# A change to a kernel

A Trainium2 kernel in raw Bass. Each change is traced through the code before it is run; then its result is given, and at the end why.

## The inputs

From the reference program:

~~~python
kernel_name = 'mk_gnn_resnorm_d2_gnn_r8_73d3f7'
~~~

The reference program's inputs, by name, type and shape:

~~~text
x: float32 [6250, 128]
src: int32 [106250]
dst: int32 [106250]
edge_type_40: int32 [106250]
edge_weight: float32 [106250]
L0_gnn_rFeatures: float32 [40, 128]
L0_gnn_relation_weights: float32 [40, 128, 128]
L0_gnn_loop_weight: float32 [128, 128]
L1_gnn_W1: float32 [128, 128]
L1_gnn_W2: float32 [128, 128]
L1_gnn_b1: float32 [1, 128]
L1_gnn_b2: float32 [1, 128]
~~~

## The kernel

This version passes the check below. Parts that the changes do not touch are left out, as marked.

~~~python
from contextlib import ExitStack
import concourse.bass as bass
from concourse import mybir
ALU = mybir.AluOpType
ACT = mybir.ActivationFunctionType
AX_X = mybir.AxisListType.X
F32 = mybir.dt.float32
F32R = mybir.dt.float32r
BF16 = mybir.dt.bfloat16
I32 = mybir.dt.int32
P = 128
TILE_EDGES = P
GROUP_TILES = 4
GROUP_EDGES = GROUP_TILES * TILE_EDGES
ITER_GROUPS = 4
SLOTS = ITER_GROUPS * GROUP_TILES
WINDOW = 64
TILE_WINDOW = 12
ITER_WINDOW = 136
LAGS = (6, 5)
ADD_LAG = 8
# ... lines 22 to 25 left out
SPLIT_TILES = 7
NO_TYPE = 1 << 10
NO_NODE = 1 << 20
# ... lines 29 to 31 left out
BANK = 512
def at_least(eng, sem, count):
    if not isinstance(count, int) or count > 0:
        eng.wait_ge(sem, count)
def build(nc, x, src, dst, edge_type, edge_weight, r_features, r_weights, loop_weight,
          w1, w2, b1, b2, out):
    N, D = x.shape
    E = src.shape[0]
    R = r_weights.shape[0]
    assert D == P
    NODE_TILES = -(-N // P)
    LAST_ROWS = N - (NODE_TILES - 1) * P
    NP = NODE_TILES * P
    GROUPS = -(-E // (ITER_GROUPS * GROUP_EDGES)) * ITER_GROUPS
    ITERS = GROUPS // ITER_GROUPS
    GROUP_BLOCKS = -(-GROUPS // P)
    ACC_COLS = NP + ITER_WINDOW
    TILES = ITERS * SLOTS
    JOINT = R * TILE_WINDOW
    S_COLS = R * ITER_WINDOW
    DVE_ONEHOTS = tuple(k for k in range(SLOTS) if k not in ACT_ONEHOTS)
# ... lines 53 to 58 stand in the diff
    x1_rows = nc.dram_tensor("layer0_result", [N, D], F32, kind="Internal").ap()
    SPANS = 5
    with ExitStack() as ctx:
        def sb(name, shape, dt=F32):
            return ctx.enter_context(nc.sbuf_tensor(name, shape, dt))
        def sem(name):
            return ctx.enter_context(nc.semaphore(name))
# ... lines 66 to 68 left out
        zeros_wide = sb("zeros_wide", [P, S_COLS // 20])
        window_iota = sb("window_iota", [P, WINDOW])
        type_iota = sb("type_iota", [P, R])
        group_floor = sb("group_floor", [P, GROUP_BLOCKS])
        joint_iota = sb("joint_iota", [P, JOINT])
        relation_w = sb("relation_w", [P, R * D])
# ... lines 75 to 89 left out
        group_base = sb("group_base", [1, GROUPS], I32)
        tile_base = sb("tile_base", [1, ITERS, SLOTS], I32)
        tile_base_f = sb("tile_base_f", [1, ITERS, SLOTS])
        tile_offset_f = sb("tile_offset_f", [1, ITERS, SLOTS])
        tile_offset = sb("tile_offset", [1, ITERS, SLOTS], I32)
        offset_span = sb("offset_span", [1, 2])
        offset_over = sb("offset_over", [1, 2])
# ... lines 97 to 100 left out
        raw_src = [raw(0).bitcast(I32), raw(1).bitcast(I32)]
        raw_dst = [raw(2).bitcast(I32), raw(3).bitcast(I32)]
        raw_type = [raw(4).bitcast(I32), raw(5).bitcast(I32)]
        raw_weight = [raw(6), raw(7)]
        f_src = [raw(8), raw(9)]
        f_dst = [raw(10), raw(11)]
        f_type = [raw(12), raw(13)]
        f_local = [raw(14), raw(15)]
        f_joint = [raw(16), raw(17)]
        f_inside = [raw(18), raw(19)]
        f_tile_local = [raw(2), raw(3)]
        span = sb("span", [P, GROUP_BLOCKS, SPANS])
        span_over = sb("span_over", [P, GROUP_BLOCKS, SPANS])
        over_sum = sb("over_sum", [1, 3])
# ... lines 115 to 122 stand in the diff
        onehot = sb("onehot", [P, ITER_GROUPS, GROUP_TILES, WINDOW])
        dst_onehot = sb("dst_onehot", [P, ITER_GROUPS, GROUP_TILES, WINDOW], BF16)
# ... lines 125 to 131 stand in the diff
        product_t = sb("product_t", [P, P])
        type_mask = sb("type_mask", [P, R])
        small = sb("small", [P, 16])
        degree, degree_root, degree_norm = small[:, 0:1], small[:, 1:2], small[:, 2:3]
# ... lines 136 to 144 left out
        psum = ctx.enter_context(nc.psum_tensor("psum", [P, 8, BANK], F32))
        RING = 4
        SUM_BANK, NODE_BANK, COUNT_BANKS = 4, 6, (5, 7)
        node_bias = psum[:, NODE_BANK, 0:P]
        node_degree = psum[:, NODE_BANK, P:P + 1]
        node_proj = psum[:, NODE_BANK, 2 * P:3 * P]
# ... lines 151 to 156 stand in the diff
        consts_set = sem("consts_set")
        dve_prep = sem("dve_prep")
        floats_ready = sem("floats_ready")
        prep_transposed = sem("prep_transposed")
        prep_stored_act = sem("prep_stored_act")
        prep_stored_dve = sem("prep_stored_dve")
        over_ready = sem("over_ready")
        over_summed = sem("over_summed")
        general_set = sem("general_set")
        x_loaded = sem("x_loaded")
        x_high_ready = sem("x_high_ready")
        x_low_ready = sem("x_low_ready")
        parts_stored = sem("parts_stored")
        joint_ready_dve = sem("joint_ready_dve")
        joint_ready_act = sem("joint_ready_act")
        distance_ready = sem("distance_ready")
        tile_sums_ready = sem("tile_sums_ready")
        tile_added = sem("tile_added")
        sums_cleared = sem("sums_cleared")
        iter_products_part = sem("iter_products_part")
# ... lines 177 to 181 left out
        offsets_set = sem("offsets_set")
# ... lines 183 to 187 left out
        gather_done = [sem(f"gather_done{k}") for k in range(SLOTS)]
# ... lines 189 to 193 left out
        sums_added = sem("sums_added")
        gen_rel = sem("gen_rel")
        gen_eq = sem("gen_eq")
        gen_onehot_ready = sem("gen_onehot_ready")
# ... lines 198 to 203 stand in the diff
        degree_ready = sem("degree_ready")
        root_ready = sem("root_ready")
        norm_ready = sem("norm_ready")
        proj_ready = sem("proj_ready")
# ... lines 208 to 222 left out
        result_ready = sem("result_ready")
        x1_stored = sem("x1_stored")
        out_stored = sem("out_stored")
        def group_no(layer, i, q):
            return layer * GROUPS + i * ITER_GROUPS + q + 1
        def tile_no(layer, j):
            return layer * NODE_TILES + j + 1
        PREP = [(a, b) for a in range(6) for b in range(GROUP_BLOCKS)]
        prep_in = [f_joint, f_src, f_type, f_local, f_dst, raw_weight]
        prep_out = [e_joint, e_src, e_type, e_local, e_dst, e_weight]
        def fast_or_general(eng, engine, fast, slow):
            eng.wait_ge(general_set, 1)
            flag = engine.value_load(general[0:1, 0:1], min_val=0, max_val=1)
            with eng.If(flag < 1):
# ... lines 237 to 239 left out
        def tile_count(i, k):
            return i * SLOTS + k + 1
# ... lines 242 to 281 left out
        def _(sp):
            def load_edges():
                FULL = E // GROUP_EDGES
                for b in range(GROUP_BLOCKS):
                    g0, g1 = b * P, min((b + 1) * P, FULL)
                    for dram, tiles in ((dst, raw_dst), (src, raw_src), (edge_type, raw_type),
                                        (edge_weight, raw_weight)):
                        sp.dma_start(tiles[b][0:g1 - g0, :],
                                     dram[g0 * GROUP_EDGES:g1 * GROUP_EDGES].rearrange(
                                         "(g e) -> g e", e=GROUP_EDGES)).then_inc(edges_in, 16)
                rest = E - FULL * GROUP_EDGES
                for dram, tiles in ((dst, raw_dst), (src, raw_src), (edge_type, raw_type),
# ... lines 294 to 327 stand in the diff
                sink, stored = (x1_rows, x1_stored) if layer == 0 else (out, out_stored)
                if isinstance(j, int) and j == NODE_TILES - 1:
                    rows = slice(j * P, N)
                    n = LAST_ROWS
# ... lines 332 to 334 left out
                sp.dma_start(node_x[0:n, :], source[rows, :]).then_inc(node_loaded, 16)
                sp.wait_ge(result_ready, tile_no(layer, j))
                sp.dma_start(sink[rows, :], result[0:n, :]).then_inc(stored, 16)
            for layer in range(2):
                if layer == 1:
                    sp.wait_ge(x1_stored, 16 * NODE_TILES)
                node_tile(layer, 0)
                with sp.Fori(1, NODE_TILES - 1) as j:
                    node_tile(layer, j)
                node_tile(layer, NODE_TILES - 1)
            sp.wait_ge(out_stored, 16 * NODE_TILES)
        @block.gpsimd
        def _(pool):
            nc.gpsimd.memset(raw_dst[1], NO_NODE).then_inc(pad_set, 1)
            nc.gpsimd.memset(raw_src[1], 0).then_inc(pad_set, 1)
            nc.gpsimd.memset(raw_type[1], NO_TYPE).then_inc(pad_set, 1)
            nc.gpsimd.memset(raw_weight[1], 0.0).then_inc(pad_set, 1)
            nc.gpsimd.memset(tile_base[:, :, :], 0).then_inc(pad_set, 1)
            nc.gpsimd.memset(ones[:, :], 1.0).then_inc(consts_set, 1)
            nc.gpsimd.memset(identity[:, :], 0.0).then_inc(consts_set, 1)
            nc.gpsimd.memset(zeros[:, :], 0.0).then_inc(consts_set, 1)
            nc.gpsimd.iota(window_iota[:, :], pattern=[[1, WINDOW]], base=0, channel_multiplier=0,
                           allow_small_or_imprecise_dtypes=True).then_inc(consts_set, 1)
            nc.gpsimd.iota(type_iota[:, :], pattern=[[1, R]], base=0, channel_multiplier=0,
                           allow_small_or_imprecise_dtypes=True).then_inc(consts_set, 1)
            nc.gpsimd.iota(joint_iota[:, :], pattern=[[1, JOINT]], base=0, channel_multiplier=0,
                           allow_small_or_imprecise_dtypes=True).then_inc(consts_set, 1)
            nc.gpsimd.iota(group_floor[:, :], pattern=[[P // ITER_GROUPS * P, GROUP_BLOCKS]],
                           base=-P * (LAGS[1] - 1), channel_multiplier=P // ITER_GROUPS,
                           allow_small_or_imprecise_dtypes=True).then_inc(consts_set, 1)
# ... lines 365 to 370 stand in the diff
                for h in range(2):
                    pool.wait_ge(rows_ready, 2 * (layer * ITERS + i) + h + 1)
                    pool.nop(nofuse=True)
                    for k in range(h * SLOTS // 2, (h + 1) * SLOTS // 2):
                        nc.gpsimd.indirect_dma_start(
                            slots[:, k, :], None, rows,
                            bass.IndirectOffsetOnAxis(ap=gather_rows[:, k:k + 1], axis=0),
# ... lines 378 to 384 stand in the diff
                    iteration(layer, i)
        @block.scalar
        def _(act):
            FIRSTS = -(-E // TILE_EDGES)
            act.wait_ge(pad_set, 5)
# ... lines 390 to 408 stand in the diff
                else:
                    at_least(act, tile_sums_ready, TILES)
                    at_least(act, sums_ready, group_no(0, i, 2 * h + 1) - ITER_GROUPS)
                nc.scalar.copy(gather_rows[:, h * SLOTS // 2:(h + 1) * SLOTS // 2].rearrange(
                    "p (g q) -> p g q", q=GROUP_TILES),
                    e_src[:, bass.ds(i * ITER_GROUPS + 2 * h, 2), :]).then_inc(rows_ready, 1)
            def iteration0(i, s, j, last_j):
                for k in range(SLOTS):
# ... lines 417 to 420 left out
                    if k in CLEARS:
                        part = CLEARS[k]
                        at_least(act, iter_products_part, CLEAR_PARTS * (i - 2) + part + 1)
# ... lines 424 to 448 left out
            def copy_counts(done, j):
                at_least(act, counts_added, done)
                at_least(act, bias_ready, j)
                nc.scalar.copy(count_tile[:, :], counts[:, bass.ds(j * P, P)]).then_inc(count_tile_ready, 1)
# ... lines 453 to 478 left out
            fast_or_general(act, nc.scalar,
                            lambda: run_fast_pairs(act, LAGS[0], iteration0, node_tile0,
                                                   lambda: norm_sqrt(0, ITERS - 1 - LAGS[0])),
# ... lines 482 to 485 left out
        @block.vector
        def _(dve):
            steps = [0]
            def step(ins):
# ... lines 490 to 570 stand in the diff
                                         ALU.add))
# ... lines 572 to 582 stand in the diff
                    type_onehot[:, q, :, :], type_iota[:, None, :].to_broadcast([P, GROUP_TILES, R]),
                    kind[:, :, None].to_broadcast([P, GROUP_TILES, R]), ALU.is_equal
                ).then_inc(type_onehot_ready, 1)
            def make_dst_onehot(g, hot):
                local = e_local[:, bass.ds(g, 1), :].rearrange("p a q -> p (a q)")
                return nc.vector.tensor_tensor(
                    hot, window_iota[:, None, :].to_broadcast([P, GROUP_TILES, WINDOW]),
                    local[:, :, None].to_broadcast([P, GROUP_TILES, WINDOW]), ALU.is_equal)
            def make_weighted_onehot(i, q):
                g = i * ITER_GROUPS + q
                hot = onehot[:, q, :, :]
                at_least(dve, sums_ready, group_no(0, i, q) - ITER_GROUPS)
# ... lines 595 to 597 left out
                nc.vector.tensor_tensor(hot, hot, weight[:, :, None].to_broadcast([P, GROUP_TILES, WINDOW]),
                                        ALU.mult).then_inc(onehot_ready, 1)
# ... lines 600 to 603 left out
            def add_counts(i, q):
# ... lines 605 to 609 left out
                nc.vector.tensor_tensor(near, near, count_sums(q),
                                        ALU.add).then_inc(counts_added, 1)
            def add_sums(i, q):
# ... lines 613 to 617 left out
                nc.vector.tensor_tensor(near, near, psum[:, q, 0:WINDOW], ALU.add).then_inc(sums_added, 1)
# ... lines 619 to 623 left out
            def load_offsets(i, half):
                row = tile_offset[0:1, bass.ds(i, 1), half * SLOTS // 2:(half + 1) * SLOTS // 2]
                return nc.values_load_multi_w_load_instructions(row.rearrange("a i k -> a (i k)"), engines=(mybir.EngineType.DVE,),
                                            min_val=0, max_val=ITER_WINDOW - TILE_WINDOW,
                    skip_runtime_bounds_check_because="tile_offset is clamped to these bounds")[1]
            def add_tile(i, s, k, offset):
# ... lines 630 to 633 left out
                at_least(dve, tile_added, n - 1)
                near = sums[:, s, :].rearrange("p (r n) -> p r n", r=R)[:, :, bass.ds(offset, TILE_WINDOW)]
                tile_sums = psum[:, k % RING, 0:JOINT].rearrange("p (r n) -> p r n", r=R)
                nc.vector.tensor_tensor(near, near, tile_sums, ALU.add).then_inc(tile_added, 1)
            def add_iteration(i):
                base = load_base(i * ITER_GROUPS)
                dve.wait_ge(iter_products_part, CLEAR_PARTS * (i + 1))
                at_least(dve, iter_added, i)
                near = acc[:, bass.ds(base, ITER_WINDOW)]
                nc.vector.tensor_tensor(near, near, psum[:, SUM_BANK, 0:ITER_WINDOW],
# ... lines 644 to 660 stand in the diff
                    if k % GROUP_TILES == 3:
                        make_dst_onehot(g, dst_onehot[:, q, :, :]).then_inc(onehot_ready, 1)
                    if k == 10 and j is not None:
# ... lines 664 to 671 left out
                    if k >= ADD_LAG:
                        add_tile(i, s, k - ADD_LAG, offsets[k - ADD_LAG])
                    elif not first:
                        add_tile(i - 1, 1 - s, k + SLOTS - ADD_LAG, offsets[k])
# ... lines 676 to 682 left out
            def finish0():
                last = ITERS - 1
                offsets = load_offsets(last, 1)
# ... lines 686 to 695 left out
                dve.wait_ge(iter_added, ITERS)
            def make_messages(g, q):
                for k in range(GROUP_TILES):
# ... lines 699 to 701 left out
                    nc.vector.tensor_tensor(residual[:, :], gathered_parts[:, slot, 0, :].bitcast(F32),
                                            gathered_parts[:, slot, 1, :].bitcast(F32),
                                            ALU.add).then_inc(parts_summed, 1)
# ... lines 705 to 707 left out
                    for r in range(R):
# ... lines 709 to 718 left out
                        if r == 0:
                            ins = nc.vector.tensor_scalar(message, product, mask, None, ALU.mult)
                        else:
                            dve.wait_ge(message_step, n * R + r)
                            ins = nc.vector.scalar_tensor_tensor(message, product, mask, message,
                                                                 ALU.mult, ALU.add)
                        ins.then_inc(message_step, 1)
                dve.wait_ge(message_step, (g + 1) * GROUP_TILES * R)
# ... lines 727 to 730 left out
            def general_iteration(layer, i):
                this_iteration[0] = i
                for q in range(ITER_GROUPS):
# ... lines 734 to 741 left out
                    def window(w):
# ... lines 743 to 746 left out
                        else:
                            nc.vector.tensor_scalar(rel_dst[:, :], rel_dst[:, :], -float(WINDOW), None,
                                                    ALU.add).then_inc(gen_rel, 1)
# ... lines 750 to 761 left out
                        if layer == 0:
                            nc.vector.tensor_scalar(rel_dst[:, :], rel_dst[:, :], 0.0, None,
                                                    ALU.add).then_inc(gen_onehot_ready, 1)
                        else:
                            weight = e_weight[:, bass.ds(g, 1), :].rearrange("p a q -> p (a q)")
                            nc.vector.tensor_tensor(hot, hot,
                                                    weight[:, :, None].to_broadcast([P, GROUP_TILES, WINDOW]),
                                                    ALU.mult).then_inc(gen_onehot_ready, 1)
# ... lines 770 to 774 left out
                        nc.vector.tensor_tensor(near, near, psum[:, 0, 0:WINDOW], ALU.add).then_inc(gen_added, 1)
# ... lines 776 to 796 left out
            def norm_eps(layer, j):
                dve.wait_ge(mean_var_ready, tile_no(layer, j))
                nc.vector.tensor_scalar(var_eps, mean_var[:, 1:2], LN_EPS, None, ALU.add).then_inc(var_eps_ready, 1)
# ... lines 800 to 802 left out
            def norm_result(layer, j):
                dve.wait_ge(rstd_ready, tile_no(layer, j))
                at_least(dve, x1_stored if layer == 0 else out_stored, 16 * j)
                nc.vector.tensor_scalar(result[:, :], residual[:, :], mean_var[:, 0:1], rstd,
                                        ALU.subtract, ALU.mult).then_inc(result_ready, 1)
# ... lines 808 to 811 left out
            def take_bias(j):
# ... lines 813 to 815 left out
                nc.vector.tensor_tensor(agg_t[:, :], cols, node_bias, ALU.add).then_inc(agg_ready, 1)
# ... lines 817 to 823 left out
            def add_residual(j):
                dve.wait_ge(activated_ready, j + 1)
                dve.wait_ge(node_loaded, 16 * (j + 1))
                nc.vector.tensor_tensor(residual[:, :], activated[:, :], node_x[:, :],
                                        ALU.add).then_inc(residual_ready, 1)
# ... lines 829 to 833 left out
            def node_tile1(j):
# ... lines 835 to 839 left out
                nc.vector.tensor_tensor(product_t[:, :], cols, node_bias,
                                        ALU.mult).then_inc(agg_ready, 1)
# ... lines 842 to 849 left out
                nc.vector.scalar_tensor_tensor(residual[:, :], activated[:, :], inv_length, node_x[:, :],
                                               ALU.mult, ALU.add).then_inc(residual_ready, 1)
                layer_norm(1, j)
            def finish1():
                for q in range(ITER_GROUPS):
                    add_sums(ITERS - 1, q)
                dve.wait_ge(sums_added, GROUPS)
# ... lines 857 to 863 left out
        def _(pe):
            pe.wait_ge(consts_set, 8)
            pe.wait_ge(floats_ready, 1)
            for n, (a, b) in enumerate(PREP):
                at_least(pe, prep_stored_dve if n % 2 else prep_stored_act, (n - 8) // 2 + 1)
                for q in range(GROUP_TILES):
                    ins = nc.tensor.transpose(psum[:, n % 8, q * P:(q + 1) * P],
                                              prep_in[a][b][:, q * P:(q + 1) * P], identity[:, :])
                ins.then_inc(prep_transposed, 1)
            pe.wait_ge(over_ready, 1)
            pe.wait_ge(prep_stored_act, len(PREP) // 2)
            pe.wait_ge(prep_stored_dve, len(PREP) // 2)
# ... lines 876 to 882 stand in the diff
                for k in range(GROUP_TILES):
                    slots_ready(k0 + k)
                    ins = nc.tensor.matmul(psum[:, bank, 0:WINDOW], gathered[:, k0 + k, :], hot[:, k, :],
                                           start=(k == 0), stop=(k == GROUP_TILES - 1))
                return ins
            def group_counts(q):
                for k in range(GROUP_TILES):
                    ins = nc.tensor.matmul(count_sums(q),
                                           type_onehot[:, q, k, :], dst_onehot[:, q, k, :],
                                           start=(k == 0), stop=(k == GROUP_TILES - 1))
                return ins
            def iteration(i):
                for q in range(ITER_GROUPS):
                    pe.wait_ge(onehot_ready, group_no(1, i, q))
                    at_least(pe, sums_added, group_no(0, i, q) - ITER_GROUPS)
                    group_sums(q * GROUP_TILES, onehot[:, q, :, :],
                               lambda k: pe.wait_ge(gather_done[k], 16 * (ITERS + i + 1))).then_inc(sums_ready, 1)
            def relations(i, s, r0, r1):
                for r in range(r0, r1):
                    ins = nc.tensor.matmul(psum[:, SUM_BANK, 0:ITER_WINDOW], relation_w[:, r * D:(r + 1) * D],
                                           sums[:, s, r * ITER_WINDOW:(r + 1) * ITER_WINDOW],
                                           start=(r == 0), stop=(r == R - 1))
                    if (r + 1) % (R // CLEAR_PARTS) == 0:
# ... lines 906 to 911 stand in the diff
                        bias_products(j)
                    if j is not None and k == 6:
                        loop_product(j)
# ... lines 915 to 919 left out
                    at_least(pe, tile_added, tile_count(i, k) - RING)
                    for part in range(2):
                        ins = nc.tensor.matmul(psum[:, k % RING, 0:JOINT], gathered_parts[:, k, part, :],
                                               joint_onehot[:, k % ADD_LAG, :], start=(part == 0),
                                               stop=(part == 1))
                    ins.then_inc(tile_sums_ready, 1)
# ... lines 926 to 930 left out
                    if not first and k in RELATIONS_BEHIND:
                        if relation == 0:
                            pe.wait_ge(tile_added, i * SLOTS)
# ... lines 934 to 936 left out
            def finish0():
                pe.wait_ge(tile_added, TILES)
                pe.wait_ge(iter_added, ITERS - 1)
                relations(ITERS - 1, 1, 0, R)
            def messages(i, q):
                for k in range(GROUP_TILES):
# ... lines 943 to 947 left out
                    for c in range(CHUNKS):
                        at_least(pe, message_step, n * R + (c - 1) * CHUNK_RELATIONS)
                        nc.tensor.matmul(psum[:, c % 2, :], agg_t[:, :], relation_w[:, c * BANK:(c + 1) * BANK],
# ... lines 951 to 956 stand in the diff
                        pe.wait_ge(gather_done[k], 16 * (layer * ITERS + i + 1))
                    if layer == 0:
                        messages(i, q)
                    def window(w):
                        n = (layer * GROUPS + g) * WINDOWS + w
                        pe.wait_ge(gen_onehot_ready, n + 1)
                        at_least(pe, gen_added, n)
                        for k in range(GROUP_TILES):
                            ins = nc.tensor.matmul(psum[:, 0, 0:WINDOW], gathered[:, q * GROUP_TILES + k, :],
                                                   onehot[:, 0, k, :], start=(k == 0),
                                                   stop=(k == GROUP_TILES - 1))
                        if layer == 0:
                            ins = group_counts(0)
                        ins.then_inc(gen_sum_ready, 1)
# ... lines 971 to 976 left out
                    if layer == 0 and q % 2:
                        nc.tensor.matmul(psum[:, 2, 0:WINDOW], gathered[:, q * GROUP_TILES, :],
                                         onehot[:, 0, 0, :], start=True, stop=True).then_inc(tile_sums_ready, SLOTS // 2)
# ... lines 980 to 993 left out
            def node_tile1(j):
                n = tile_no(1, j)
                pe.wait_ge(node_loaded, 16 * n)
                pe.wait_ge(activated_ready, NODE_TILES)
# ... lines 998 to 1028 left out
~~~

## The check

Each version is built for the chip and then run in the instruction-level simulator with its race detector on. The run must end, and the outputs must be finite and agree with the reference within bounds. A version can fail by a data race, a semaphore race, a deadlock, NaN or inf, wrong values, a read of memory that it has not written, or a refusal by the build. The simulator fills memory that was never written with NaN and refuses most reads of bytes that still belong to an earlier tile.

## Change 1, to the kernel above

~~~diff
--- before.py
+++ after.py
@@ -53,6 +53,8 @@
     WINDOWS = -(-N // WINDOW)
     CHUNKS = R * D // BANK
     CHUNK_RELATIONS = BANK // D
+    SPLIT_STEPS = NODE_TILES // SPLIT_TILES
+    assert 2 * SPLIT_TILES <= SLOTS
     assert JOINT <= BANK and sum(RELATIONS_BEHIND.values()) == R and R % CLEAR_PARTS == 0
     assert GROUPS == -(-E // GROUP_EDGES) and GROUP_BLOCKS == 2 and NODE_TILES % SPLIT_TILES == 0
     x_split = nc.dram_tensor("x_split", [N, 2 * D], F32, kind="Internal").ap()
@@ -115,8 +117,8 @@
         general = sb("general", [1, 1], I32)
         gathered_parts = sb("gathered_parts", [P, SLOTS, 2, D], F32R)
         gathered = sb("gathered", [P, SLOTS, D])
-        x_in = gathered[:, 0:SPLIT_TILES, :]
-        x_parts = gathered_parts[:, 0:SPLIT_TILES, :, :]
+        x_in = [gathered[:, b * SPLIT_TILES:(b + 1) * SPLIT_TILES, :] for b in range(2)]
+        x_parts = [gathered_parts[:, b * SPLIT_TILES:(b + 1) * SPLIT_TILES, :, :] for b in range(2)]
         joint_onehot = sb("joint_onehot", [P, ADD_LAG, JOINT], F32R)
         distance = sb("distance", [P, JOINT])
         gather_rows = sb("gather_rows", [P, SLOTS], I32)
@@ -125,7 +127,8 @@
         type_onehot = sb("type_onehot", [P, ITER_GROUPS, GROUP_TILES, R], BF16)
         rel_dst = sb("rel_dst", [P, GROUP_TILES])
         acc = sb("acc", [P, ACC_COLS])
-        counts = sb("counts", [R, ACC_COLS])
+        counts_rows = sb("counts", [P, ACC_COLS])
+        counts = counts_rows[0:R, :]
         node_x = sb("node_x", [P, D])
         count_tile = sb("count_tile", [R, P])
         agg_t = sb("agg_t", [P, P])
@@ -151,6 +154,7 @@
         def count_sums(q):
             return psum[0:R, COUNT_BANKS[q % 2], 0:WINDOW]
         weights_in = sem("weights_in")
+        relation_w_in = sem("relation_w_in")
         edges_in = sem("edges_in")
         base_in = sem("base_in")
         pad_set = sem("pad_set")
@@ -198,6 +202,7 @@
         gen_sum_ready = sem("gen_sum_ready")
         gen_added = sem("gen_added")
         acc_cleared = sem("acc_cleared")
+        zeros_wide_set = sem("zeros_wide_set")
         count_tile_ready = sem("count_tile_ready")
         bias_ready = sem("bias_ready")
         agg_ready = sem("agg_ready")
@@ -294,34 +299,46 @@
                                     (edge_weight, raw_weight)):
                     sp.dma_start(tiles[-1][FULL % P:FULL % P + 1, 0:rest],
                                  dram[FULL * GROUP_EDGES:E].rearrange("(g e) -> g e", g=1)).then_inc(edges_in, 16)
-                sp.dma_start(relation_w[:, :].rearrange("p (r f) -> p r f", r=R),
-                             r_weights.rearrange("r d f -> d r f")).then_inc(weights_in, 16)
                 sp.dma_start(r_feat[:, :], r_features).then_inc(weights_in, 16)
                 sp.dma_start(loop_w[:, :], loop_weight).then_inc(weights_in, 16)
                 sp.dma_start(w1_sb[:, :], w1).then_inc(weights_in, 16)
                 sp.dma_start(w2_sb[:, :], w2).then_inc(weights_in, 16)
                 sp.dma_start(b1_sb[:, :], b1).then_inc(weights_in, 16)
                 sp.dma_start(b2_sb[:, :], b2).then_inc(weights_in, 16)
-            for step in range(NODE_TILES // SPLIT_TILES):
-                if step == 1:
-                    sp.wait_ge(pad_set, 5)
-                    load_edges()
+            def load_x(step):
+                if step >= 2:
+                    sp.wait_ge(x_high_ready, step - 1)
+                    sp.wait_ge(x_low_ready, step - 1)
                 t0 = step * SPLIT_TILES
-                at_least(sp, x_high_ready, step)
-                at_least(sp, x_low_ready, step)
                 full = min(SPLIT_TILES, N // P - t0)
-                sp.dma_start(x_in[:, 0:full, :],
+                sp.dma_start(x_in[step % 2][:, 0:full, :],
                              x[t0 * P:(t0 + full) * P, :].rearrange("(t p) d -> p t d", p=P)).then_inc(x_loaded, 16)
                 if full < SPLIT_TILES:
-                    sp.dma_start(x_in[0:LAST_ROWS, full, :], x[(t0 + full) * P:N, :]).then_inc(x_loaded, 16)
+                    sp.dma_start(x_in[step % 2][0:LAST_ROWS, full, :], x[(t0 + full) * P:N, :]
+                                 ).then_inc(x_loaded, 16)
+            def store_parts(step):
                 sp.wait_ge(x_high_ready, step + 1)
                 sp.wait_ge(x_low_ready, step + 1)
+                t0 = step * SPLIT_TILES
+                full = min(SPLIT_TILES, N // P - t0)
+                parts = x_parts[step % 2]
                 sp.dma_start(x_split[t0 * P:(t0 + full) * P, :].rearrange("(t p) d -> p t d", p=P),
-                             x_parts[:, 0:full, :, :].rearrange("p t a d -> p t (a d)").bitcast(F32)).then_inc(parts_stored, 16)
+                             parts[:, 0:full, :, :].rearrange("p t a d -> p t (a d)").bitcast(F32)
+                             ).then_inc(parts_stored, 16)
                 if full < SPLIT_TILES:
                     sp.dma_start(x_split[(t0 + full) * P:N, :],
-                                 x_parts[0:LAST_ROWS, full, :, :].rearrange("p a d -> p (a d)").bitcast(F32)
+                                 parts[0:LAST_ROWS, full, :, :].rearrange("p a d -> p (a d)").bitcast(F32)
                                  ).then_inc(parts_stored, 16)
+            load_x(0)
+            load_x(1)
+            sp.wait_ge(pad_set, 5)
+            load_edges()
+            for step in range(SPLIT_STEPS):
+                store_parts(step)
+                if step + 2 < SPLIT_STEPS:
+                    load_x(step + 2)
+            sp.dma_start(relation_w[:, :].rearrange("p (r f) -> p r f", r=R),
+                         r_weights.rearrange("r d f -> d r f")).then_inc(relation_w_in, 16)
             def node_tile(layer, j):
                 at_least(sp, residual_ready, tile_no(layer, j) - 1)
                 source = x if layer == 0 else x1_rows
@@ -365,6 +382,8 @@
             pool.wait_ge(consts_set, 7)
             nc.gpsimd.affine_select(out=identity[:, :], in_=identity[:, :], compare_op=ALU.not_equal, fill=1.0,
                                     base=0, pattern=[[-1, P]], channel_multiplier=1).then_inc(consts_set, 1)
+            nc.gpsimd.memset(acc[:, :], 0.0).then_inc(acc_cleared, 1)
+            nc.gpsimd.memset(counts_rows[:, :], 0.0).then_inc(acc_cleared, 1)
             def iteration(layer, i):
                 rows, slots = (x_split, gathered_parts[:, :, :, :].rearrange("p s a d -> p s (a d)").bitcast(F32)
                                ) if layer == 0 else (x1_rows, gathered[:, :, :])
@@ -378,7 +397,7 @@
                         ).then_inc(gather_done[k], 16)
             for layer in range(2):
                 if layer == 0:
-                    pool.wait_ge(parts_stored, 16 * (NODE_TILES // SPLIT_TILES + 1))
+                    pool.wait_ge(parts_stored, 16 * (SPLIT_STEPS + 1))
                 else:
                     pool.wait_ge(x1_stored, 16 * NODE_TILES)
                 with pool.Fori(0, ITERS) as i:
@@ -390,19 +409,24 @@
             act.dma_start(tile_base[:, :, :].rearrange("a i k -> a (i k)")[:, 0:FIRSTS],
                           dst.rearrange("(a n) -> a n", a=1)[:, 0:E:TILE_EDGES],
                           allow_slow_non_contiguous=True).then_inc(base_in, 16)
-            for step in range(NODE_TILES // SPLIT_TILES):
-                at_least(act, parts_stored, 16 * step)
-                act.wait_ge(x_loaded, 16 * (step + 1 + (step == NODE_TILES // SPLIT_TILES - 1)))
-                nc.scalar.copy(x_parts[:, :, 0, :], x_in[:, :, :]).then_inc(x_high_ready, 1)
-            for n, (a, b) in enumerate(PREP):
-                if n % 2 == 0:
-                    act.wait_ge(prep_transposed, n + 1)
-                    g0, g1 = b * P, min((b + 1) * P, GROUPS)
-                    nc.scalar.copy(prep_out[a][:, g0:g1, :],
-                                   psum[:, n % 8, :].rearrange("p (q g) -> p g q", q=GROUP_TILES)[:, 0:g1 - g0, :]
-                                   ).then_inc(prep_stored_act, 1)
+            def split_high(step):
+                at_least(act, parts_stored, 16 * (step - 1))
+                act.wait_ge(x_loaded, 16 * (step + 1 + (step == SPLIT_STEPS - 1)))
+                nc.scalar.copy(x_parts[step % 2][:, :, 0, :], x_in[step % 2][:, :, :]).then_inc(x_high_ready, 1)
+            def store_prep(n):
+                a, b = PREP[n]
+                act.wait_ge(prep_transposed, n + 1)
+                g0, g1 = b * P, min((b + 1) * P, GROUPS)
+                nc.scalar.copy(prep_out[a][:, g0:g1, :],
+                               psum[:, n % 8, :].rearrange("p (q g) -> p g q", q=GROUP_TILES)[:, 0:g1 - g0, :]
+                               ).then_inc(prep_stored_act, 1)
+            prep_behind = {SPLIT_STEPS - 4: (0, 2, 4), SPLIT_STEPS - 3: (6, 8), SPLIT_STEPS - 1: (10,)}
+            for step in range(SPLIT_STEPS):
+                split_high(step)
+                for n in prep_behind.get(step, ()):
+                    store_prep(n)
             act.wait_ge(prep_stored_dve, len(PREP) // 2)
-            act.wait_ge(acc_cleared, 3)
+            act.wait_ge(zeros_wide_set, 1)
             def write_rows(layer, i, h):
                 if layer == 0:
                     at_least(act, tile_sums_ready, tile_count(i, (h + 1) * SLOTS // 2 - 1) - SLOTS)
@@ -490,81 +514,97 @@
                 steps[0] += 1
                 ins.then_inc(dve_prep, 1)
                 dve.wait_ge(dve_prep, steps[0])
-            def split(step):
+            def split_low(step):
                 dve.wait_ge(x_high_ready, step + 1)
-                nc.vector.tensor_tensor(x_parts[:, :, 1, :], x_in[:, :, :], x_parts[:, :, 0, :].bitcast(F32),
+                nc.vector.tensor_tensor(x_parts[step % 2][:, :, 1, :], x_in[step % 2][:, :, :],
+                                        x_parts[step % 2][:, :, 0, :].bitcast(F32),
                                         ALU.subtract).then_inc(x_low_ready, 1)
-            for n in range(NODE_TILES // SPLIT_TILES):
-                split(n)
-            nc.vector.memset(zeros_wide[:, :], 0.0).then_inc(acc_cleared, 1)
-            nc.vector.memset(counts[:, :], 0.0).then_inc(acc_cleared, 1)
-            nc.vector.memset(acc[:, :], 0.0).then_inc(acc_cleared, 1)
-            dve.wait_ge(edges_in, 16 * 4 * (GROUP_BLOCKS + 1))
-            for b in range(GROUP_BLOCKS):
-                nc.vector.tensor_copy(f_dst[b], raw_dst[b])
-                nc.vector.tensor_copy(f_src[b], raw_src[b])
-                ins = nc.vector.tensor_copy(f_type[b], raw_type[b])
-            step(ins)
-            for b in range(GROUP_BLOCKS):
-                nc.vector.tensor_scalar(f_local[b], f_dst[b], f_dst[b][:, 0:1], None, ALU.subtract)
-                for q in range(GROUP_TILES):
-                    tile = slice(q * P, (q + 1) * P)
-                    ins = nc.vector.tensor_scalar(f_tile_local[b][:, tile], f_dst[b][:, tile],
-                                                  f_dst[b][:, q * P:q * P + 1], None, ALU.subtract)
-            step(ins)
-            for b in range(GROUP_BLOCKS):
-                ins = nc.vector.scalar_tensor_tensor(f_joint[b], f_type[b], float(TILE_WINDOW), f_tile_local[b],
-                                                     ALU.mult, ALU.add)
-            ins.then_inc(floats_ready, 1)
-            dve.wait_ge(floats_ready, 1)
-            dve.wait_ge(consts_set, 8)
-            for b in range(GROUP_BLOCKS):
-                nc.vector.scalar_tensor_tensor(f_inside[b], f_local[b], float(NO_NODE // 2), f_local[b],
-                                               ALU.is_lt, ALU.mult)
-                nc.vector.tensor_reduce(span[:, b, 0:1], f_local[b], AX_X, ALU.min)
-                nc.vector.tensor_reduce(span[:, b, 3:4], f_tile_local[b], AX_X, ALU.min)
-                ins = nc.vector.tensor_tensor(span[:, b, 2:3], group_floor[:, b:b + 1], f_dst[b][:, 0:1],
-                                              ALU.subtract)
-            step(ins)
-            for b in range(GROUP_BLOCKS):
-                ins = nc.vector.tensor_reduce(span[:, b, 1:2], f_inside[b], AX_X, ALU.max)
-            step(ins)
-            for b in range(GROUP_BLOCKS):
-                ins = nc.vector.scalar_tensor_tensor(f_inside[b], f_tile_local[b], float(NO_NODE // 2),
-                                                     f_tile_local[b], ALU.is_lt, ALU.mult)
-            step(ins)
-            for b in range(GROUP_BLOCKS):
-                ins = nc.vector.tensor_reduce(span[:, b, 4:5], f_inside[b], AX_X, ALU.max)
-            step(ins)
-            for b in range(GROUP_BLOCKS):
-                for n, (bound, op) in enumerate(((0.0, ALU.is_lt), (float(WINDOW), ALU.is_ge), (0.0, ALU.is_gt),
-                                                 (0.0, ALU.is_lt), (float(TILE_WINDOW), ALU.is_ge))):
-                    ins = nc.vector.tensor_scalar(span_over[:, b, n:n + 1], span[:, b, n:n + 1], bound, None, op)
-            ins.then_inc(over_ready, 1)
-            dve.wait_ge(base_in, 16)
-            step(nc.vector.tensor_copy(tile_base_f[:, :, :], tile_base[:, :, :]))
-            step(nc.vector.tensor_tensor(tile_offset_f[:, :, :], tile_base_f[:, :, :],
-                                         tile_base_f[:, :, 0:1].to_broadcast([1, ITERS, SLOTS]), ALU.subtract))
-            nc.vector.tensor_scalar(group_base[:, :], tile_base_f[:, :, :].rearrange("a i k -> a (i k)")[
-                :, 0:TILES:GROUP_TILES], 0.0, float(N - 1), ALU.max, ALU.min)
-            PAD_TILES = TILES - -(-E // TILE_EDGES)
-            step(nc.vector.memset(tile_offset_f[:, ITERS - 1, SLOTS - PAD_TILES:SLOTS], 0.0))
-            nc.vector.tensor_reduce(offset_span[:, 0:1], tile_offset_f[:, :, :].rearrange("a i k -> a (i k)"),
-                                    AX_X, ALU.min)
-            step(nc.vector.tensor_reduce(offset_span[:, 1:2], tile_offset_f[:, :, :].rearrange("a i k -> a (i k)"),
-                                         AX_X, ALU.max))
-            nc.vector.tensor_scalar(offset_over[:, 0:1], offset_span[:, 0:1], 0.0, None, ALU.is_lt)
-            nc.vector.tensor_scalar(offset_over[:, 1:2], offset_span[:, 1:2], float(ITER_WINDOW - TILE_WINDOW),
-                                    None, ALU.is_gt)
-            nc.vector.tensor_scalar(tile_offset[:, :, :], tile_offset_f[:, :, :], 0.0,
-                                    float(ITER_WINDOW - TILE_WINDOW), ALU.max, ALU.min).then_inc(offsets_set, 1)
-            for n, (a, b) in enumerate(PREP):
-                if n % 2 == 1:
-                    dve.wait_ge(prep_transposed, n + 1)
-                    g0, g1 = b * P, min((b + 1) * P, GROUPS)
-                    nc.vector.tensor_copy(prep_out[a][:, g0:g1, :],
-                                          psum[:, n % 8, :].rearrange("p (q g) -> p g q", q=GROUP_TILES)[:, 0:g1 - g0, :]
-                                          ).then_inc(prep_stored_dve, 1)
+            def store_prep(n):
+                a, b = PREP[n]
+                dve.wait_ge(prep_transposed, n + 1)
+                g0, g1 = b * P, min((b + 1) * P, GROUPS)
+                nc.vector.tensor_copy(prep_out[a][:, g0:g1, :],
+                                      psum[:, n % 8, :].rearrange("p (q g) -> p g q", q=GROUP_TILES)[:, 0:g1 - g0, :]
+                                      ).then_inc(prep_stored_dve, 1)
+            def edge_floats():
+                dve.wait_ge(edges_in, 16 * 4 * (GROUP_BLOCKS + 1))
+                for b in range(GROUP_BLOCKS):
+                    nc.vector.tensor_copy(f_dst[b], raw_dst[b])
+                    nc.vector.tensor_copy(f_src[b], raw_src[b])
+                    ins = nc.vector.tensor_copy(f_type[b], raw_type[b])
+                step(ins)
+            def local_destinations():
+                for b in range(GROUP_BLOCKS):
+                    nc.vector.tensor_scalar(f_local[b], f_dst[b], f_dst[b][:, 0:1], None, ALU.subtract)
+                    for q in range(GROUP_TILES):
+                        tile = slice(q * P, (q + 1) * P)
+                        ins = nc.vector.tensor_scalar(f_tile_local[b][:, tile], f_dst[b][:, tile],
+                                                      f_dst[b][:, q * P:q * P + 1], None, ALU.subtract)
+                step(ins)
+                for b in range(GROUP_BLOCKS):
+                    ins = nc.vector.scalar_tensor_tensor(f_joint[b], f_type[b], float(TILE_WINDOW), f_tile_local[b],
+                                                         ALU.mult, ALU.add)
+                ins.then_inc(floats_ready, 1)
+                dve.wait_ge(floats_ready, 1)
+            def find_spans():
+                dve.wait_ge(consts_set, 8)
+                for b in range(GROUP_BLOCKS):
+                    nc.vector.scalar_tensor_tensor(f_inside[b], f_local[b], float(NO_NODE // 2), f_local[b],
+                                                   ALU.is_lt, ALU.mult)
+                    nc.vector.tensor_reduce(span[:, b, 0:1], f_local[b], AX_X, ALU.min)
+                    nc.vector.tensor_reduce(span[:, b, 3:4], f_tile_local[b], AX_X, ALU.min)
+                    ins = nc.vector.tensor_tensor(span[:, b, 2:3], group_floor[:, b:b + 1], f_dst[b][:, 0:1],
+                                                  ALU.subtract)
+                step(ins)
+                for b in range(GROUP_BLOCKS):
+                    ins = nc.vector.tensor_reduce(span[:, b, 1:2], f_inside[b], AX_X, ALU.max)
+                step(ins)
+                for b in range(GROUP_BLOCKS):
+                    ins = nc.vector.scalar_tensor_tensor(f_inside[b], f_tile_local[b], float(NO_NODE // 2),
+                                                         f_tile_local[b], ALU.is_lt, ALU.mult)
+                step(ins)
+                for b in range(GROUP_BLOCKS):
+                    ins = nc.vector.tensor_reduce(span[:, b, 4:5], f_inside[b], AX_X, ALU.max)
+                step(ins)
+                for b in range(GROUP_BLOCKS):
+                    for n, (bound, op) in enumerate(((0.0, ALU.is_lt), (float(WINDOW), ALU.is_ge), (0.0, ALU.is_gt),
+                                                     (0.0, ALU.is_lt), (float(TILE_WINDOW), ALU.is_ge))):
+                        ins = nc.vector.tensor_scalar(span_over[:, b, n:n + 1], span[:, b, n:n + 1], bound, None, op)
+                ins.then_inc(over_ready, 1)
+            def tile_offsets():
+                dve.wait_ge(base_in, 16)
+                step(nc.vector.tensor_copy(tile_base_f[:, :, :], tile_base[:, :, :]))
+                step(nc.vector.tensor_tensor(tile_offset_f[:, :, :], tile_base_f[:, :, :],
+                                             tile_base_f[:, :, 0:1].to_broadcast([1, ITERS, SLOTS]), ALU.subtract))
+                nc.vector.tensor_scalar(group_base[:, :], tile_base_f[:, :, :].rearrange("a i k -> a (i k)")[
+                    :, 0:TILES:GROUP_TILES], 0.0, float(N - 1), ALU.max, ALU.min)
+                PAD_TILES = TILES - -(-E // TILE_EDGES)
+                step(nc.vector.memset(tile_offset_f[:, ITERS - 1, SLOTS - PAD_TILES:SLOTS], 0.0))
+                nc.vector.tensor_reduce(offset_span[:, 0:1], tile_offset_f[:, :, :].rearrange("a i k -> a (i k)"),
+                                        AX_X, ALU.min)
+                step(nc.vector.tensor_reduce(offset_span[:, 1:2], tile_offset_f[:, :, :].rearrange("a i k -> a (i k)"),
+                                             AX_X, ALU.max))
+                nc.vector.tensor_scalar(offset_over[:, 0:1], offset_span[:, 0:1], 0.0, None, ALU.is_lt)
+                nc.vector.tensor_scalar(offset_over[:, 1:2], offset_span[:, 1:2], float(ITER_WINDOW - TILE_WINDOW),
+                                        None, ALU.is_gt)
+                nc.vector.tensor_scalar(tile_offset[:, :, :], tile_offset_f[:, :, :], 0.0,
+                                        float(ITER_WINDOW - TILE_WINDOW), ALU.max, ALU.min).then_inc(offsets_set, 1)
+            nc.vector.memset(zeros_wide[:, :], 0.0).then_inc(zeros_wide_set, 1)
+            split_low(0)
+            split_low(1)
+            edge_floats()
+            split_low(2)
+            local_destinations()
+            split_low(3)
+            tile_offsets()
+            for n in (1, 3, 5):
+                store_prep(n)
+            split_low(4)
+            find_spans()
+            split_low(5)
+            for n in (7, 9, 11):
+                store_prep(n)
+            split_low(6)
             dve.wait_ge(over_summed, 1)
             dve.wait_ge(offsets_set, 1)
             step(nc.vector.tensor_reduce(over_sum[:, 0:1], psum[0:1, SUM_BANK, 0:GROUP_BLOCKS * SPANS], AX_X,
@@ -572,11 +612,11 @@
             step(nc.vector.tensor_tensor(over_sum[:, 1:2], over_sum[:, 0:1], offset_over[:, 0:1], ALU.add))
             step(nc.vector.tensor_tensor(over_sum[:, 2:3], over_sum[:, 1:2], offset_over[:, 1:2], ALU.add))
             nc.vector.tensor_scalar(general[:, :], over_sum[:, 2:3], 0.5, None, ALU.is_gt).then_inc(general_set, 1)
-            dve.wait_ge(weights_in, 16 * 7)
+            dve.wait_ge(weights_in, 16 * 6)
             step(nc.vector.tensor_tensor(loop_plus_i[:, :], loop_w[:, :], identity[:, :], ALU.add))
             step(nc.vector.tensor_tensor(b12_sb[:, :], b1_sb[:, :], b2_sb[:, :], ALU.add))
             dve.wait_ge(prep_stored_act, len(PREP) // 2)
-            dve.wait_ge(acc_cleared, 3)
+            dve.wait_ge(acc_cleared, 2)
             def make_type_onehot(g, q):
                 kind = e_type[:, bass.ds(g, 1), :].rearrange("p a q -> p (a q)")
                 nc.vector.tensor_tensor(
@@ -644,17 +684,18 @@
                                         ALU.add).then_inc(iter_added, 1)
             def iteration0(i, s, j, last_j):
                 first = isinstance(i, int) and i == 0
-                offsets = None if first else load_offsets(i - 1, 1)
                 for k in range(SLOTS):
                     q = k // GROUP_TILES
                     g = i * ITER_GROUPS + q
-                    if k == ADD_LAG:
-                        offsets = load_offsets(i, 0)
                     if k in DVE_ONEHOTS:
                         at_least(dve, tile_sums_ready, tile_count(i, k) - ADD_LAG)
                         key = e_joint[:, :, :].rearrange("p g q -> p (g q)")[:, bass.ds(i * SLOTS + k, 1)]
                         nc.vector.tensor_scalar(joint_onehot[:, k % ADD_LAG, :], joint_iota[:, :], key, None,
                                                 ALU.is_equal).then_inc(joint_ready_dve, 1)
+                    if k == 0 and not first:
+                        offsets = load_offsets(i - 1, 1)
+                    if k == ADD_LAG:
+                        offsets = load_offsets(i, 0)
                     if k % GROUP_TILES == 1:
                         at_least(dve, counts_ready, group_no(0, i, q) - ITER_GROUPS)
                         make_type_onehot(g, q)
@@ -876,7 +917,7 @@
             nc.tensor.matmul(psum[0:1, SUM_BANK, 0:GROUP_BLOCKS * SPANS], ones[:, 0:1],
                              span_over[:, :, :].rearrange("p b s -> p (b s)"), start=True, stop=True
                              ).then_inc(over_summed, 1)
-            pe.wait_ge(weights_in, 16 * 7)
+            pe.wait_ge(weights_in, 16 * 6)
             pe.wait_ge(general_set, 1)
             def group_sums(k0, hot, slots_ready):
                 bank = k0 // GROUP_TILES % RING
@@ -906,6 +947,8 @@
                         ins.then_inc(iter_products_part, 1)
             def iteration0(i, s, j, last_j):
                 first = isinstance(i, int) and i == 0
+                if isinstance(i, int) and i == 1:
+                    pe.wait_ge(relation_w_in, 16)
                 relation = 0
                 for k in range(SLOTS):
                     if j is not None and k == 1:
@@ -951,6 +994,8 @@
                                          start=True, stop=True).then_inc(products_ready, 1)
                 pe.wait_ge(message_step, (i * ITER_GROUPS + q + 1) * GROUP_TILES * R)
             def general_iteration(layer, i):
+                if isinstance(i, int) and layer == 0:
+                    pe.wait_ge(relation_w_in, 16)
                 for q in range(ITER_GROUPS):
                     g = i * ITER_GROUPS + q
                     for k in range(q * GROUP_TILES, (q + 1) * GROUP_TILES):
~~~

### Trace

1. The diff, hunk by hunk.
 - `SPLIT_STEPS = NODE_TILES // SPLIT_TILES`, with an assert that 14 slots fit in 16.
 - `x_in` and `x_parts` become two buffers each: slots 0-6 and 7-13 of `gathered` and `gathered_parts`.
 - `counts` becomes rows 0..R of a 128-partition tensor.
 - New semaphores: `relation_w_in`, `zeros_wide_set`.
 - SP: the `relation_w` load moves to the end; `load_x`/`store_parts` are pipelined two deep over `x_loaded` and `parts_stored`.
 - Pool: clears `acc` and `counts_rows`, two increments of `acc_cleared`.
 - ACT: `split_high` waits for `parts_stored` one step later; prep stores are interleaved; it waits on `zeros_wide_set`.
 - DVE: preparation is cut into functions and interleaved with `split_low`; `weights_in` count is 96; `acc_cleared` count is 2.
 - DVE `iteration0`: `load_offsets(i - 1, 1)` moves behind the k = 0 one-hot.
 - PE: `weights_in` count is 96; waits for `relation_w_in` are added.

2. Number of steps. DVE calls `split_low(0)` to `split_low(6)`, so the code is written for SPLIT_STEPS = 7. `prep_behind` then has keys 3, 4 and 6, covering the even preps 0, 2, 4, 6, 8, 10. DVE stores 1, 3, 5, 7, 9, 11. Six each match `len(PREP) // 2`.

3. Can the new order deadlock? SP issues load 0 and load 1, then edges, then `store_parts(0)`, which needs high 1 and low 1. ACT gives high 1 after x_loaded 16, and DVE gives low 1. Load 2 follows. DVE's `split_low(2)` needs high 3, which needs load 2 and one store; none of these waits on later DVE work. `floats_ready` follows `local_destinations`. PE can transpose preps 0 to 7 at once, since (7-8)//2+1 = 0. ACT at step 3 raises high before stores 0, 2, 4, so `split_low(3)` can go. Prep 8 needs one ACT store, prep 9 one DVE store, preps 10 and 11 two each; DVE has stored 1, 3, 5 before `split_low(4)`. ACT's 6 and 8 come after step 4. Step 6 needs parts_stored 80, stores 0 to 4, and load 6, which follows store 4, which needs low 5; `split_low(4)` gives it. No cycle.

4. Are buffers reused too early, by the counts? `load_x(2)` waits for high and low at 1, the split of step 0, the last user of that input buffer. Load 6 waits for 5, the split of step 4. That closes the input side. On the output side `split_high(2)` waits `16 * (2 - 1)` = 16 and `split_high(6)` waits 80. As totals these mean stores 0 and 0-4, provided that the increments come in store order. Whether they do is the next question.

5. Which increments can meet `x_loaded` >= 16? SP runs `load_x(0)` and `load_x(1)` with nothing between:
 `if step >= 2:`
 guards only later steps. Both DMAs end in `.then_inc(x_loaded, 16)`. ACT then does `act.wait_ge(x_loaded, 16 * (step + 1 + ...))`, 16 for step 0. Both transfers are in flight when that wait runs. The Trainium skill's DMA page says that completion is not FIFO per issuing engine, and that a semaphore shared by two DMAs in flight can reach the count before the first has landed, because the 16 engines finish independently. Engine completions of load 1 can thus fill the 16 while part of load 0 is missing. ACT would then copy `x_in[0]` before it has all arrived. In the old loop load n+1 was issued only after `x_high_ready` had reached n+1, hence after load n's wait; only one step's load was ever pending, and the last step's two DMAs were awaited together.

6. Is this only at the start? Middle trip: load 3 is issued after `store_parts(1)`, which needs high 2 and low 2; load 2 may still be in flight, since nothing there waits on x_loaded. ACT's step-2 wait is for 48, and increments of load 3 can contribute. At the end, step 5 waits 96 while the two DMAs of load 6 may run: load 6 waits for high 5 and low 5, which prove load 4 only. Step 6 alone waits for the full 128. The overlap recurs.

7. Does `parts_stored` suffer too? Store 0 is issued after high 1 and low 1. `split_high(1)` waits `16 * 0`, so no wait at all, and store 1 can be issued while store 0 is pending. Then `split_high(2)` waits for 16, which both stores can supply. If store 1 supplies it, ACT overwrites `x_parts[0]` while store 0 still reads it. The former wait of `16 * step` kept one store step pending. Pool's wait for `16 * (SPLIT_STEPS + 1)` = 128 is the whole total and is sound.

8. The other semaphores. `weights_in` has six DMAs left (r_feat, loop_w, w1, w2, b1, b2), 96 in total, awaited whole. `edges_in` is awaited at 16*4*3 = 192: four full-row loads in each of two blocks and four rests, whole. `acc_cleared` has two pool increments, awaited at 2. `zeros_wide_set` has one. These close by totals.

9. Moved clears. DVE adds into `acc` and `counts` after `acc_cleared` 2. ACT's `copy_counts` waits on `counts_added`, which comes from DVE after that point. ACT formerly waited for all three clears and now waits for `zeros_wide_set`, the buffer filled by DVE's own memset. GpSimd writes SBUF here, which is legal. `counts_rows` adds no bytes per partition, since the reservation spans all partitions anyway.

10. Unwritten reads? `split_high(6)` copies all seven tiles of `x_in[0]`; rows past LAST_ROWS in the last tile hold step 4's data, loaded full. Initialised.

11. `offsets` in `iteration0`: when `first`, it is unset until k = 8, and the use at k < 8 is under `elif not first`. At k = 0 otherwise it is set before `add_tile`. Sound.

12. `relation_w`: PE waits when `i` is the Python int 1, before the first `relations`, which `not first` guards. Whether the fast driver passes an int 1, and the general loop an int at layer 0, lies in left-out lines. No finding rests on it.

13. Weighing. Arithmetic, deadlock order and initialisation hold. What does not hold is the meaning of intermediate DMA counts: `x_loaded` 16 with two loads outstanding is met first, and `parts_stored` 16 follows. A detector that treats the two DMAs as unordered should report a wait that different increments can meet, ahead of the data race it would permit. The remaining chance of passing is that the simulator orders same-queue completions. The forecast is a semaphore race on `x_loaded`.

Verdict before the run: it fails with a semaphore race (chance of passing: 27 in 100).

### Result

The version failed with a semaphore race.

~~~text
SemaphoreRace: Activation (I-328) waits for semaphore $114 x_loaded >= 16, which can be met by SP (I-52) (incremented it to 16) and also by SP (I-53) (incremented it to 32): on hardware the wait may pass after either.
~~~

## Trying a fix

Step 5 found this fault: Activation I-328 is step 0's wait for `x_loaded` >= 16, and SP's I-52 and I-53 are the loads of steps 0 and 1. Step 7's same slip on `parts_stored` is mended too, with one semaphore per buffer for each.

~~~diff
--- before.py
+++ after.py
@@ -168,8 +168,8 @@
         over_summed = sem("over_summed")
         general_set = sem("general_set")
-        x_loaded = sem("x_loaded")
+        x_loaded = [sem(f"x_loaded{b}") for b in range(2)]
         x_high_ready = sem("x_high_ready")
         x_low_ready = sem("x_low_ready")
-        parts_stored = sem("parts_stored")
+        parts_stored = [sem(f"parts_stored{b}") for b in range(2)]
         joint_ready_dve = sem("joint_ready_dve")
         joint_ready_act = sem("joint_ready_act")
@@ -313,8 +313,9 @@
                 full = min(SPLIT_TILES, N // P - t0)
                 sp.dma_start(x_in[step % 2][:, 0:full, :],
-                             x[t0 * P:(t0 + full) * P, :].rearrange("(t p) d -> p t d", p=P)).then_inc(x_loaded, 16)
+                             x[t0 * P:(t0 + full) * P, :].rearrange("(t p) d -> p t d", p=P)
+                             ).then_inc(x_loaded[step % 2], 16)
                 if full < SPLIT_TILES:
                     sp.dma_start(x_in[step % 2][0:LAST_ROWS, full, :], x[(t0 + full) * P:N, :]
-                                 ).then_inc(x_loaded, 16)
+                                 ).then_inc(x_loaded[step % 2], 16)
             def store_parts(step):
                 sp.wait_ge(x_high_ready, step + 1)
@@ -325,9 +326,9 @@
                 sp.dma_start(x_split[t0 * P:(t0 + full) * P, :].rearrange("(t p) d -> p t d", p=P),
                              parts[:, 0:full, :, :].rearrange("p t a d -> p t (a d)").bitcast(F32)
-                             ).then_inc(parts_stored, 16)
+                             ).then_inc(parts_stored[step % 2], 16)
                 if full < SPLIT_TILES:
                     sp.dma_start(x_split[(t0 + full) * P:N, :],
                                  parts[0:LAST_ROWS, full, :, :].rearrange("p a d -> p (a d)").bitcast(F32)
-                                 ).then_inc(parts_stored, 16)
+                                 ).then_inc(parts_stored[step % 2], 16)
             load_x(0)
             load_x(1)
@@ -398,5 +399,7 @@
             for layer in range(2):
                 if layer == 0:
-                    pool.wait_ge(parts_stored, 16 * (SPLIT_STEPS + 1))
+                    for b in range(2):
+                        pool.wait_ge(parts_stored[b], 16 * ((SPLIT_STEPS + 1 - b) // 2
+                                                            + (b == (SPLIT_STEPS - 1) % 2)))
                 else:
                     pool.wait_ge(x1_stored, 16 * NODE_TILES)
@@ -411,6 +414,6 @@
                           allow_slow_non_contiguous=True).then_inc(base_in, 16)
             def split_high(step):
-                at_least(act, parts_stored, 16 * (step - 1))
-                act.wait_ge(x_loaded, 16 * (step + 1 + (step == SPLIT_STEPS - 1)))
+                at_least(act, parts_stored[step % 2], 16 * (step // 2))
+                act.wait_ge(x_loaded[step % 2], 16 * (step // 2 + 1 + (step == SPLIT_STEPS - 1)))
                 nc.scalar.copy(x_parts[step % 2][:, :, 0, :], x_in[step % 2][:, :, :]).then_inc(x_high_ready, 1)
             def store_prep(n):
~~~

Each semaphore now serves one buffer. Its next load or store is issued only after ACT has waited for the previous one. With seven steps, the last load wait is 80, and Pool waits for stores at 80 and 48. Two more semaphores are needed. The main risks are a left-out use of either old name and a second fault, likely around the moved `relation_w` wait, whose driver is not printed. Chance of passing: 77 in 100.

The patched version passed the check.

The pass confirms that the simulator's race detector accepts the order with one semaphore per buffer; the patched version was not run on a chip. By the printed waits the patch cures the fault and keeps two loads and two stores in flight, so it gives up only two more semaphores. The load hunks and the store hunks were run together, so no run tested the store hunks alone. The forecast's worry about a second fault rested on left-out lines and did not come true.

## Why change 1 failed

The deciding rule is in the Trainium skill's DMA page: completion is not FIFO per issuing engine, so DMAs in flight together on one semaphore can fill each other's counts, and a wait for less than their total does not show which has landed; the page's advice is one semaphore per slot. For DMA increments, as here, one that a wait did not count is safe only if ordered after that wait or after the counted increments. Before the change, `at_least(sp, x_high_ready, step)` held each load behind ACT's previous wait.

That page reports stale partitions on trn2 from such sharing, so ACT could copy part of `x_in[0]` before it lands.

The trace in hindsight. The forecast was right. Step 5 decided it, and step 6 carried it on to the waits for 48 and 96. The message also settles the doubt in step 13 that the simulator might order same-queue completions. Step 7's second fault was never reported, since the failing run ended at `x_loaded` and the patch mended both semaphores together; it rests on the code. Step 12 touched left-out lines, and the patched version passes with those waits unchanged.

To carry over. When a loop of DMAs is made two deep, check for each intermediate wait, for loads and for stores alike, that every increment it does not count is ordered after the wait or after the increments it counts. Where one is not, give each buffer its own semaphore or issue the later DMA only after the wait, and then check the waits again.
